# A change to a kernel

A Trainium2 kernel in raw Bass. Each change is traced through the code before it is run; then its result is given, and at the end why.

## The inputs

From the reference program:

~~~python
kernel_name = 'mk_audio_tower_d1_tok_audfeat512_r4_549df8'
~~~

The reference program's inputs, by name, type and shape:

~~~text
x: float32 [32, 1024, 48]
L0_tok_chan_w: float32 [64, 8]
L0_tok_chan_b: float32 [64, 8]
L0_tok_conv_w: float32 [128, 512, 8]
L0_tok_marker: float32 [128]
L0_attn_qkv_w: float32 [384, 128]
L0_attn_qkv_b: float32 [384]
L0_attn_out_w: float32 [128, 128]
L0_attn_out_b: float32 [128]
L0_ffn_Wg: float32 [128, 8]
L0_ffn_bg: float32 [8]
L0_ffn_W1: float32 [8, 128, 128]
L0_ffn_b1: float32 [8, 128]
L0_ffn_W2: float32 [8, 128, 128]
L0_ffn_b2: float32 [8, 128]
~~~

## The kernel

This version passes the check below. Parts that the changes do not touch are left out, as marked.

~~~python
from contextlib import ExitStack
import numpy as np
import concourse.bass as bass
from concourse import mybir
ALU = mybir.AluOpType
ACT = mybir.ActivationFunctionType
F32 = mybir.dt.float32
F32R = mybir.dt.float32r
I32 = mybir.dt.int32
AX = mybir.AxisListType
P = 128
BATCH, T_RAW, CHANS = 32, 1024, 48
PATCH, PER_CHAN, MAX_CHANS = 8, 8, 64
TOKENS = T_RAW // PATCH
HID = 128
HEADS, HD = 8, 16
EXPERTS = 8
KCH = PATCH * CHANS // P
GB = 4
GROUPS = BATCH // GB
GT = GB * TOKENS
TILES = BATCH + 1
MT = BATCH
EPS = 1e-5
SCALE = HD ** -0.5
XSLOTS = 4
EARLY = 5
COLS = {}
def _columns():
    at = 0
# ... lines 31 to 35 left out
        COLS[name] = (at, n)
        at += n
    return at
NCOLS = _columns()
def audio_tower_kernel(nc, xt, convw, consts, wqkv, wo, w1, w2, b2bd, out):
# ... lines 41 to 43 left out
    with ctx:
# ... lines 45 to 48 left out
        cst = sb("cst", [P, NCOLS])
        def const(name):
            at, n = COLS[name]
            return cst[:, at:at + n]
        conv_sb = sb("conv_sb", [P, KCH, PER_CHAN, HID])
        weff = sb("weff", [P, KCH, HID])
        cbw = sb("cbw", [P, KCH, HID])
        ones = sb("ones", [P, P])
        pe_bias = sb("pe_bias", [P, HID])
        x_sb = sb("x_sb", [P, XSLOTS, KCH, GT])
        h = sb("h", [P, TILES, HID])
        stats = sb("stats", [P, TILES, 6])
# ... lines 61 to 63 left out
        wqkv_sb = sb("wqkv_sb", [P, 5, HID])
        wo_sb = sb("wo_sb", [P, HID])
        ident_r = sb("ident_r", [P, P], F32R)
        ones_head = sb("ones_head", [P, 2, 32])
        xn = sb("xn", [P, 2, GB, HID])
        xnT = sb("xnT", [P, 2, GT])
        xnT_m = sb("xnT_m", [P, 1])
# ... lines 71 to 81 left out
        negm = [sb(f"negm{s}", [P, P], F32R) for s in range(2)]
# ... lines 83 to 91 left out
        km_pad = sb("km_pad", [P, P])
# ... lines 93 to 95 left out
        km_stack = sb("km_stack", [P, HEADS // 2, P], F32R)
        qm_shift = sb("qm_shift", [P, 2 * 120 + HEADS])
        vm_heads, bv_wide = cbw[:, 0, :], cbw[:, 1, :]
# ... lines 99 to 106 left out
        w1_sb = conv_flat[:, 0:EXPERTS * HID].rearrange("p (e n) -> p e n", e=EXPERTS)
        w2_sb = conv_flat[:, EXPERTS * HID:2 * EXPERTS * HID].rearrange("p (e n) -> p e n", e=EXPERTS)
        b2_sb = conv_flat[:, 2 * EXPERTS * HID:(2 * EXPERTS + GB) * HID].rearrange("p (b n) -> p b n", b=GB)
# ... lines 110 to 117 left out
        at = TILES * P
# ... lines 119 to 124 left out
        wgrpT = sb("wgrpT", [P, P])
        banks = ctx.enter_context(nc.psum_tensor("banks", [P, 8, 512], F32))
        def bank(n, k=1):
            return banks[:, n:n + k, :].rearrange("p a b -> p (a b)")
        consts_in = sem("consts_in")
        conv_in = sem("conv_in")
        weights_in = sem("weights_in")
        ffn_in = sem("ffn_in")
        x_in = [sem(f"x_in{s}") for s in range(XSLOTS)]
# ... lines 134 to 143 left out
        bias_sum = sem("bias_sum")
        setup_xn = sem("setup_xn")
        stats_done = sem("stats_done")
# ... lines 147 to 149 left out
        pe_bias_done = sem("pe_bias_done")
        weff_done = sem("weff_done")
        tok_done = sem("tok_done")
        h_done = sem("h_done")
# ... lines 154 to 156 left out
        xn_done = sem("xn_done")
        ready = {k: sem(f"{k}_ready") for k in ("xnT", "q", "qp", "k", "kp", "v", "smk", "out")}
        taken = {k: sem(f"{k}_taken") for k in ("xnT", "q", "qp", "k", "kp", "v", "smk", "out")}
        setup_ready = sem("setup_ready")
        setup_taken = sem("setup_taken")
        marker_set = sem("marker_set")
# ... lines 163 to 172 left out
        max_scored = sem("max_scored")
# ... lines 174 to 206 left out
        def groups(eng, step):
            step(0, 0)
            with eng.Fori(1, GROUPS - 4, 2) as g:
# ... lines 210 to 213 left out
        def between(steps, g, e):
            if isinstance(g, int) and g < 3 and e % 3 == 1:
# ... lines 216 to 218 left out
        def ffn_groups(eng, experts):
            for g in range(3):
                experts(g)
            with eng.Fori(3, GROUPS - 1, 1) as g:
                experts(g)
            experts(GROUPS - 1)
            experts(GROUPS, BATCH)
        def part(n):
            return slice(0, EARLY * GB) if n == 0 else slice(EARLY * GB, TILES)
        @block.sync
        def _(sp):
            sp.dma_start(cst[:, :], consts).then_inc(consts_in, 16)
            sp.dma_start(conv_sb[:, :, :, :], convw).then_inc(conv_in, 16)
            for g in range(XSLOTS):
# ... lines 233 to 245 stand in the diff
                    dst = parts_dram[bass.ds(g, 1), which].rearrange("g h a d n -> g a h d n")[0, part]
                    sp.dma_start(dst, split[:, 2 * which + part, :].bitcast(F32)).then_inc(parts_out[which], 16)
            def stack_q(g, s):
                for e in range(2):
                    for j in range(4):
                        row = P // 2 * e + HD * j
                        src = parts_dram[bass.ds(g, 1), 0].rearrange(
                            "g (r e) a d n -> g e a d r n", e=2)[0, e, j // 2]
                        dst = q_stack[s][row:row + HD, e:HEADS:2, :, :].rearrange("p r b t -> p r (b t)")
                        sp.dma_start(dst.bitcast(F32), src).then_inc(q_stacked[s], 16)
            def stack_k(g, s):
                for e in range(2):
                    src = parts_dram[bass.ds(g, 1), 1].rearrange("g (r e) a d n -> g e (a d) r n", e=2)[0, e]
                    for j in range(2):
                        row = P // 2 * e + 2 * HD * j
                        dst = k_stack[s][row:row + 2 * HD, :, :, :].rearrange("p r b t -> p r (b t)")
                        sp.dma_start(dst.bitcast(F32), src).then_inc(k_stacked[s], 16)
            def hold(signal, value):
                sp.wait_ge(signal, value)
                if not isinstance(value, int):
                    sp.sem_inc(sp_held, 1)
            def put_both(g):
                hold(q_split, g + 1)
                put(0, g)
                hold(k_split, g + 1)
                put(1, g)
            def stack_both(g, s, late):
                if late:
                    hold(scored, (g - 1) * GB)
                hold(parts_out[0], (g + 1) * 32)
                stack_q(g, s)
                hold(parts_out[1], (g + 1) * 32)
                stack_k(g, s)
# ... lines 279 to 285 stand in the diff
                    row = P // 2 * e + HD * j
                    sp.dma_start(km_rows[row:row + HD, :],
                                 km_dram.rearrange("(r e) d -> e d r", e=2)[e],
# ... lines 289 to 294 stand in the diff
                put_both(g + 1)
            with sp.Fori(2, GROUPS - 3, 2) as g:
                ahead(g, 0)
                ahead(g + 1, 1)
            ahead(GROUPS - 2, 0)
            stack_both(GROUPS - 1, 1, True)
            def store(g):
                sp.wait_ge(y_taken, (g + 1) * EXPERTS)
                sp.dma_start(out[bass.ds(g * GB, GB), 1:TOKENS + 1, :].rearrange("b t c -> t b c"),
                             h[:, bass.ds(g * GB, GB), :]).then_inc(stored, 16)
            with sp.Fori(0, GROUPS, 1) as g:
                store(g)
            sp.wait_ge(y_taken, (GROUPS + 1) * EXPERTS)
            sp.dma_start(out[:, 0, :], h[0:BATCH, MT, :]).then_inc(stored, 16)
            sp.wait_ge(stored, 16 * (GROUPS + 1))
        @block.gpsimd
        def _(pool):
            def hold(signal, value):
                pool.wait_ge(signal, value)
                if not isinstance(value, int):
# ... lines 315 to 317 left out
            def stage_a(g, s, first):
                hold(xn_done, g + 1)
                if first:
                    pool.wait_ge(marker_set, 1)
                pool.tensor_tensor(h[:, bass.ds(g * GB, GB), :], h[:, bass.ds(g * GB, GB), :],
                                   obias[:, :].rearrange("p (a n) -> p a n", a=1).to_broadcast([P, GB, HID]),
                                   ALU.add).then_inc(h_biased, 1)
                for which, halves in ((0, ("q", "qp")), (1, ("k", "kp"))):
                    x32 = q32[:, :, :] if which == 0 else k_all[:, bass.ds(g * GB, GB), :]
# ... lines 327 to 329 left out
                    hold(taken[halves[0]], g + 1)
                    hold(taken[halves[1]], g + 1)
                    if which == 0 and (not isinstance(g, int) or g >= 1):
                        hold(ready["smk"], g)
                    pool.tensor_tensor(x32, rope_a[:, which], rope_b[:, which],
                                       ALU.add).then_inc(rope_summed, 1)
                    hold(rope_summed, 2 * g + which + 1)
                    if not isinstance(g, int) or g >= 1:
# ... lines 338 to 343 left out
            def keep_v(g, s):
                hold(taken["v"], g + 1)
                pool.tensor_copy(v_all[:, bass.ds(g * GB, GB), :], v_fix[:, s]).then_inc(v_kept, 1)
# ... lines 347 to 352 left out
            def keep(g, s):
                hold(x2t_taken, g + 1)
                pool.tensor_copy(x2T[:, bass.ds(g * GT, GT)], xnT[:, s, :]).then_inc(x2_kept, 1)
            def regroup(g):
                if not isinstance(g, int) or g >= 1:
                    hold(wT_ready, g)
                pool.tensor_copy(wgrp[:, :].rearrange("p (b e) -> p b e", b=GB),
                                 gate[:, bass.ds(g * GB, GB), :]).then_inc(wgrp_done, 1)
# ... lines 361 to 372 left out
            pool.tensor_copy(x2T[:, GROUPS * GT:], xnT[:, 0, 0:P]).then_inc(x2_kept, 1)
# ... lines 374 to 378 left out
        def _(act):
            act.wait_ge(consts_in, 16)
            nc.scalar.copy(ident_r[:, :], const("ident")).then_inc(ident_r_done, 1)
            def take_x2(g):
# ... lines 383 to 387 left out
                nc.scalar.copy(xnT[:, s, :], bank(6)).then_inc(x2t_taken, 1)
            def take_xnT(g, s):
                act.wait_ge(ready["xnT"], g + 1)
                nc.scalar.copy(xnT[:, s, :], bank(6)).then_inc(taken["xnT"], 1)
            def take_v(g, s):
                act.wait_ge(ready["v"], g + 1)
                if not isinstance(g, int) or g >= 2:
                    act.wait_ge(v_kept, g - 1)
                nc.scalar.copy(v_fix[:, s], bank(7).rearrange("p (b n) -> p b n", b=GB)).then_inc(taken["v"], 1)
            def take_smk(g):
                act.wait_ge(ready["smk"], g + 1)
                nc.scalar.copy(smk_sb[:, bass.ds(g * GB, GB), :], bank(7).rearrange("p (b n) -> p b n", b=GB)[:, :, 0:HEADS]
                               ).then_inc(taken["smk"], 1)
            def exps(n, b, late):
# ... lines 402 to 408 left out
                at, _ = COLS["hide_high"]
# ... lines 410 to 442 left out
            def take_last_x2():
# ... lines 444 to 446 left out
                nc.scalar.copy(xnT[:, 0, 0:P], bank(6)[:, 0:P]).then_inc(x2t_taken, 1)
# ... lines 448 to 451 left out
            def gelu(n, e, cols, late):
# ... lines 453 to 455 left out
                else:
                    act.wait_ge(pv_done, BATCH)
                at, _ = COLS["b1"]
                nc.scalar.activation(hid[:, e % 2, 0:cols], bank(e % 2)[:, 0:cols], ACT.Gelu,
                                     bias=cst[:, at + e:at + e + 1]).then_inc(gelu_done, 1)
            def experts(g, cols=GT):
                static = isinstance(g, int)
                rows = GB * EXPERTS if cols == GT else EXPERTS
                for e in range(EXPERTS):
                    gelu(g * EXPERTS + e, e, cols, not static or g >= 1 or e >= 2)
                    if e == 1:
                        act.wait_ge(wT_ready, g + 1)
                        if not static or g >= 1:
                            act.wait_ge(b2_ready, g)
                        nc.scalar.copy(wgrpT[0:rows, 0:min(cols, P)],
                                       bank(5)[0:rows, 0:min(cols, P)]).then_inc(wT_taken, 1)
                    between(BETWEEN, g, e)
            ffn_groups(act, experts)
        @block.vector
        def _(dve):
            v = nc.vector
            links = [0]
            def link(ins):
# ... lines 479 to 533 stand in the diff
                t = [ln_tmp[:, c, 0:n] for c in range(5)]
                y = rstd[:, tiles]
                v.tensor_tensor(t[0], me, mo, ALU.add)
                v.tensor_tensor(t[1], me, mo, ALU.subtract)
                link(v.tensor_tensor(t[2], se, so, ALU.add))
                link(v.tensor_tensor(t[3], t[1], t[1], ALU.mult))
                link(v.scalar_tensor_tensor(out=t[1], in0=t[3], scalar=float(HID) / 4, in1=t[2],
                                            op0=ALU.mult, op1=ALU.add))
                link(v.tensor_scalar(t[4], t[1], 1.0 / HID, EPS, ALU.mult, ALU.add))
                link(v.tensor_scalar(y.bitcast(I32), t[4].bitcast(I32), -0.5, float(0x5f3759df),
                                     ALU.mult, ALU.add))
                for _ in range(3):
                    link(v.tensor_tensor(t[1], y, y, ALU.mult))
                    link(v.scalar_tensor_tensor(out=t[2], in0=t[1], scalar=-0.5, in1=t[4],
                                                op0=ALU.mult, op1=ALU.mult))
                    link(v.scalar_tensor_tensor(out=y, in0=t[2], scalar=1.5, in1=y,
# ... lines 550 to 565 stand in the diff
            v.tensor_tensor(qm[:, 1:2], bank(3)[:, 1:2], cst[:, bias_at + 2:bias_at + 3],
                            ALU.add).then_inc(km_set, 1)
            dve.wait_ge(km_set, 1)
            v.tensor_scalar(km_pad[:, :].rearrange("p (a n) -> p a n", a=4)[:, :, 0:HEADS],
                            const("headmask").rearrange("p (a h) -> p a h", a=1).to_broadcast([P, 4, HEADS]),
                            qm[:, 1:2], None, ALU.mult)
            v.tensor_scalar(qm_shift[:, 120:120 + HEADS], const("headmask"), qm[:, 0:1], None, ALU.mult)
            v.tensor_scalar(qm_tiled[:, :, :],
                            const("headmask").rearrange("p (a h) -> p a h", a=1).to_broadcast([P, 16, HEADS]),
                            qm[:, 0:1], None, ALU.mult)
            v.tensor_copy(vm_row[:, :], bank(3)[0:1, 128:256])
            at, _ = COLS["low_key"]
            low_key = cst[:, at:at + 1]
            link(v.tensor_tensor(vm_heads[:, :], bank(3)[:, 128:256], const("headrows"), ALU.mult))
            v.scalar_tensor_tensor(out=one_parts[:, :], in0=const("headrows"), scalar=low_key,
                                   in1=const("headrows"), op0=ALU.mult, op1=ALU.subtract)
            link(v.tensor_scalar(vm_hid[:, :], vm_heads[:, :], low_key, None, ALU.mult))
            v.tensor_tensor(vm_parts[:, :], vm_hid[:, :], vm_heads[:, :], ALU.subtract)
            at, _ = COLS["parity"]
            for e in range(2):
                v.tensor_scalar(wo_head[:, e, :], wo_sb[:, :], cst[:, at + e:at + e + 1], None, ALU.mult)
# ... lines 587 to 598 stand in the diff
                table = const("cos" if c % 2 == 0 else "sin")
                dst = (rope_a if c % 2 == 0 else rope_b)[:, c // 2]
                dve.wait_ge(ready[name], g + 1)
                if not isinstance(g, int) or g >= 1:
                    dve.wait_ge(rope_summed, 2 * g - 1 + c // 2)
                v.scalar_tensor_tensor(out=dst, in0=bank(bank_of).rearrange("p (b t) -> p b t", b=GB),
                                       scalar=cst[:, bias_at + c:bias_at + c + 1],
                                       in1=table.rearrange("p (a t) -> p a t", a=1).to_broadcast([P, GB, TOKENS]),
                                       op0=ALU.add, op1=ALU.mult).then_inc(taken[name], 1)
            def negmax_of(n, b, s, smk_ready, late):
                dve.wait_ge(max_scored, n + 1)
                v.tensor_reduce(negmax[:, b % 2, :], bank(0, 2).rearrange("p (h t) -> p h t", h=HEADS),
                                AX.X, ALU.max, negate=True).then_inc(row_max, 1)
                dve.wait_ge(row_max, n + 1)
                if smk_ready is not None:
                    dve.wait_ge(taken["smk"], smk_ready)
                if late:
                    dve.wait_ge(scored, n - 1)
                wide = [t.rearrange("p (a h) -> p a h", a=1).to_broadcast([P, 4, HEADS])
                        for t in (smk_sb[:, bass.ds(n, 1), :].rearrange("p a h -> p (a h)"),
                                  negmax[:, b % 2, :])]
                v.scalar_tensor_tensor(out=negm[b % 2][:, :].rearrange("p (a n) -> p a n", a=4)[:, :, 0:HEADS],
                                       in0=wide[0], scalar=-1.0, in1=wide[1], op0=ALU.mult, op1=ALU.min
# ... lines 622 to 626 left out
            def norm(n, b, s):
# ... lines 628 to 631 left out
                v.tensor_tensor(attT[:, s, b], od[:, 0:256].rearrange("p (e t) -> p e t", e=2),
                                rec[:, b % 2:b % 2 + 1, :].to_broadcast([P, 2, TOKENS]),
                                ALU.mult).then_inc(norm_done, 1)
            def take_out(g):
                dve.wait_ge(ready["out"], g + 1)
                dve.wait_ge(h_biased, g + 1)
                v.tensor_tensor(grp(h, g), bank(6).rearrange("p (b n) -> p b n", b=GB), grp(h, g),
                                ALU.add).then_inc(taken["out"], 1)
                dve.wait_ge(taken["out"], g + 2)
                for b in range(GB):
                    ins = v.bn_stats(stats[:, bass.ds(g * GB + b, 1), :].rearrange("p a n -> p (a n)"),
                                     h[:, bass.ds(g * GB + b, 1), :].rearrange("p a n -> p (a n)"))
                ins.then_inc(stats_done, 1)
            def stack_km():
                dve.wait_ge(km_in, 8 * 16)
                low, _ = COLS["low_row"]
                at, _ = COLS["row_parity"]
                link(v.tensor_scalar(km_hid[:, :], km_rows[:, :], cst[:, low:low + 1], None, ALU.mult))
                link(v.tensor_tensor(km_parts[:, :], km_rows[:, :], km_hid[:, :], ALU.subtract))
                for r in range(HEADS // 2):
                    ins = v.tensor_scalar(
                        km_stack[:, r, :].rearrange("p (a n) -> p a n", a=4)[:, :, 2 * r:2 * r + 2],
# ... lines 654 to 666 stand in the diff
            def x2(g):
                s = g % 2
                if g >= 2:
                    dve.wait_ge(x2t_ready, g - 1)
                else:
                    dve.wait_ge(ready["xnT"], GROUPS)
                for b in range(GB):
                    ins = normalize(xn[:, s, b, :], g * GB + b)
                ins.then_inc(x2n_done, 1)
            def take_logits(g, n=GB):
                dve.wait_ge(logits_ready, g + 1)
                v.tensor_tensor(logits[:, g * GB:g * GB + n, :],
                                bank(7)[:, 0:n * P].rearrange("p (b e) -> p b e", b=n)[:, :, 0:EXPERTS],
                                const("bg").rearrange("p (a e) -> p a e", a=1).to_broadcast([P, n, EXPERTS]),
                                ALU.add).then_inc(logits_taken, 1)
            def wide(t):
                n = t.shape[-1]
                return t.rearrange("p (n a) -> p n a", a=1).to_broadcast([P, n, EXPERTS])
            def best(scores, top, pick, tmp, t):
                n = t.stop - t.start
                rank = const("rank").rearrange("p (a e) -> p a e", a=1).to_broadcast([P, n, EXPERTS])
                link(v.tensor_reduce(top, scores, AX.X, ALU.max))
                link(v.tensor_tensor(tmp, scores, wide(top), ALU.is_equal))
                link(v.tensor_tensor(tmp, tmp, rank, ALU.mult))
                link(v.tensor_reduce(gs[:, 7, t], tmp, AX.X, ALU.max))
                link(v.tensor_tensor(pick, tmp, wide(gs[:, 7, t]), ALU.is_equal))
            def gates_up_to_gap(n):
# ... lines 694 to 696 left out
                link(v.scalar_tensor_tensor(out=gt[:, 3, t], in0=gt[:, 0, t], scalar=-3.0e38,
                                            in1=logits[:, t, :], op0=ALU.mult, op1=ALU.add))
                best(gt[:, 3, t], gs[:, 1, t], gt[:, 1, t], gt[:, 2, t], t)
                v.tensor_tensor(gs[:, 2, t], gs[:, 1, t], gs[:, 0, t], ALU.subtract).then_inc(gap_done, 1)
            def gates_from_gap(n):
                t = part(n)
                dve.wait_ge(gap_exp, n + 1)
                link(v.tensor_scalar(gs[:, 4, t], gs[:, 3, t], 1.0, None, ALU.add))
                link(v.reciprocal(gs[:, 5, t], gs[:, 4, t]))
                link(v.tensor_tensor(gs[:, 6, t], gs[:, 5, t], gs[:, 3, t], ALU.mult))
                v.tensor_tensor(gt[:, 2, t], gt[:, 0, t], wide(gs[:, 5, t]), ALU.mult)
                link(v.tensor_tensor(gt[:, 3, t], gt[:, 1, t], wide(gs[:, 6, t]), ALU.mult))
                v.tensor_tensor(gate[:, t, :], gt[:, 2, t], gt[:, 3, t], ALU.add).then_inc(gate_done, 1)
                dve.wait_ge(gate_done, n + 1)
            def dve_step(g, s):
# ... lines 712 to 722 left out
                if static and g == GROUPS - 2:
                    dve.wait_ge(stats_done, GROUPS + g - 1)
# ... lines 725 to 727 left out
                if last:
                    dve.wait_ge(stats_done, GROUPS + g - 1)
# ... lines 730 to 768 left out
            for half in range(2):
                link(v.tensor_reduce(mq[:, half, 0:1], bank(7)[:, 256 * half:256 * half + P + 1], AX.X, ALU.max))
                v.tensor_scalar(mq[:, half, 1:2], mq[:, half, 0:1], -SCALE, None,
                                ALU.mult).then_inc(mq_max, 1)
            gates_from_gap(0)
            def last_scales():
                dve.wait_ge(stats_done, 2 * GROUPS)
                layernorm_scales((GROUPS - 2) * GB, 2 * GB)
                x2(6)
            def marker_norm():
                for half in range(2):
                    dve.wait_ge(mq_exp, half + 1)
                    link(v.reciprocal(mq[:, half, 3:4], mq[:, half, 2:3]))
                    v.tensor_scalar(pmq[:, half, :], pmq[:, half, :], mq[:, half, 3:4], None,
                                    ALU.mult).then_inc(mq_norm, 1)
# ... lines 784 to 788 left out
            def marker_heads():
                dve.wait_ge(mq_step, 4)
                link(v.tensor_tensor(mq_sel[:, :, :],
                                     bank(7)[:, 0:BATCH * HEADS].rearrange("p (b h) -> p b h", b=BATCH),
                                     const("headmask").rearrange("p (a h) -> p a h", a=1)
                                     .to_broadcast([P, BATCH, HEADS]), ALU.mult))
                v.tensor_reduce(attT_m[:, :], mq_sel[:, :, :], AX.X, ALU.add).then_inc(mq_att, 1)
            def marker_residual():
                dve.wait_ge(mq_step, 5)
                link(v.tensor_tensor(h[0:BATCH, MT, :], bank(6)[0:BATCH, 0:HID], h[0:BATCH, MT, :], ALU.add))
                link(v.bn_stats(stats[:, MT, :], h[:, MT, :]))
                layernorm_scales(MT, 1)
                dve.wait_ge(x2t_ready, GROUPS - 1)
                normalize(xn[:, 0, 0, :], MT).then_inc(x2n_done, 1)
# ... lines 803 to 807 left out
            def add_y(m, e, g, tiles, rows):
                dve.wait_ge(y_ready, m + 1)
                for b in range(tiles):
                    t = h[0:rows, bass.ds(g * GB + b, 1), :].rearrange("p a n -> p (a n)")
                    w = gate[0:rows, bass.ds(g * GB + b, 1), e]
                    ins = v.scalar_tensor_tensor(out=t, in0=bank(2 + e % 2)[0:rows, b * P:b * P + P],
                                                 scalar=w, in1=t, op0=ALU.mult, op1=ALU.add)
                ins.then_inc(y_taken, 1)
                dve.wait_ge(y_taken, m + 1)
            def add_experts(g, cols=GT):
                tiles, rows = (GB, P) if cols == GT else (1, BATCH)
                for e in range(EXPERTS):
                    add_y(g * EXPERTS + e, e, g, tiles, rows)
                    between(BETWEEN, g, e)
                    if e == 3:
                        dve.wait_ge(b2_ready, g + 1)
                        t = h[0:rows, bass.ds(g * GB, tiles), :]
                        v.tensor_tensor(t, bank(4)[0:rows, 0:tiles * P].rearrange("p (b n) -> p b n", b=tiles),
                                        t, ALU.add).then_inc(b2_taken, 1)
                        dve.wait_ge(b2_taken, g + 1)
            ffn_groups(dve, add_experts)
        @block.tensor
        def _(pe):
# ... lines 831 to 841 stand in the diff
                for b in range(GB):
                    for j in range(KCH):
# ... lines 844 to 861 stand in the diff
                    pe.wait_ge(taken["kp"], g)
                if not isinstance(g, int) or g >= 3:
                    pe.wait_ge(taken["out"], g - 2)
                for b in range(GB):
                    ins = nc.tensor.transpose(bank(6)[:, b * P:(b + 1) * P], xn[:, s, b, :], ident)
                ins.then_inc(ready["xnT"], 1)
            def project(name, g, s):
                if name in ("q", "qp"):
                    pe.wait_ge(taken["xnT"], g + 1)
                if name == "q" and (not isinstance(g, int) or g >= 1):
                    pe.wait_ge(taken["v"], g)
                if name in ("k", "kp"):
                    pe.wait_ge(taken[{"k": "q", "kp": "qp"}[name]], g + 1)
                c = ("q", "qp", "k", "kp").index(name)
                mm(bank(7 if c % 2 == 0 else 6), wqkv_sb[:, c, :], xnT[:, s, :], start=True,
                   stop=True).then_inc(ready[name], 1)
            def project_v(g, s):
                pe.wait_ge(taken["smk"], g + 1)
                for b in range(GB):
                    ins = mm(bank(7)[:, b * P:(b + 1) * P], xnT[:, s, b * P:(b + 1) * P], wqkv_sb[:, 4, :],
                             start=True, stop=True)
                ins.then_inc(ready["v"], 1)
            def marker_scores(g):
                pe.wait_ge(taken["k"], g + 1)
                pe.wait_ge(q_split, g + 1)
                for b in range(GB):
                    ins = mm(bank(7)[:, b * P:(b + 1) * P], q32[:, b, :], km_pad[:, :],
                             start=True, stop=True)
                ins.then_inc(ready["smk"], 1)
            def project_out(g, s, x2_before=0):
                pe.wait_ge(norm_done, (g + 1) * GB)
                if isinstance(g, int) and g == GROUPS - 1:
                    pe.wait_ge(taken["out"], g + 1)
                elif x2_before:
                    pe.wait_ge(x2t_taken, x2_before)
                else:
                    pe.wait_ge(taken["kp"], g + 4)
                for b in range(GB):
                    for e in range(2):
                        ins = mm(bank(6)[:, b * P:(b + 1) * P], attT[:, s, b, e, :], wo_head[:, e, :],
                                 start=(e == 0), stop=(e == 1))
                ins.then_inc(ready["out"], 1)
# ... lines 904 to 913 left out
            def score(n, b, s):
# ... lines 915 to 918 left out
                for r in range(HEADS // 2):
                    at = r % 2 * 2 * P
# ... lines 921 to 930 left out
                for hd in range(HEADS):
                    ins = mm(mk, km_stack[:, hd // 2, :], q_stack[s][:, hd, b, :], start=False,
                             stop=(hd == HEADS - 1))
                ins.then_inc(scored, 1)
            def weigh(n, b, s):
# ... lines 936 to 938 left out
                mm(od[:, 0:256].rearrange("p (e t) -> p e t", e=2), vm_parts[:, :],
                   pmk_parts[:, b % 2:b % 2 + 1, :].to_broadcast([P, 2, TOKENS]), start=True, stop=False)
                for r in range(HEADS // 2):
                    mm(od[32 * r:32 * r + 32, 0:256], v_fix[:, s, b, 32 * r:32 * r + 32],
                       probs[:, b % 2, 2 * r:2 * r + 2, :].rearrange("p e t -> p (e t)"),
                       start=False, stop=True)
                mm(od[:, 256:384], one_parts[:, :], pmk_parts[:, b % 2, :], start=True, stop=False)
                for e in range(2):
                    for r in range(HEADS // 2):
                        ins = mm(od[32 * r:32 * r + 32, 256:384], ones_head[:, e, :],
                                 probs[:, b % 2, 2 * r + e, :], start=False, stop=(e == 1))
                ins.then_inc(pv_done, 1)
            def x2(g, before=None, count=None):
# ... lines 952 to 957 left out
                for b in range(GB):
                    ins = nc.tensor.transpose(bank(6)[:, b * P:(b + 1) * P], xn[:, s, b, :], ident)
                ins.then_inc(x2t_ready, 1)
            wg_at, _ = COLS["wg"]
            def gate_logits(g, before=None, tiles=GB):
                s = g % 2
                pe.wait_ge(x2t_taken, g + 1)
                if g == 0:
                    pe.wait_ge(taken["v"], GROUPS)
                else:
                    pe.wait_ge(logits_taken, g)
                if before is not None:
                    pe.wait_ge(*before)
                for b in range(tiles):
                    ins = mm(bank(7)[:, b * P:(b + 1) * P], xnT[:, s, b * P:(b + 1) * P],
                             cst[:, wg_at:wg_at + P], start=True, stop=True)
                ins.then_inc(logits_ready, 1)
            def landed(g, s):
# ... lines 976 to 990 stand in the diff
            def step(g, s):
                static = isinstance(g, int)
                first = static and g == 0
                ahead = not (static and g + 2 >= GROUPS)
                last = static and g == GROUPS - 1
                n = g * GB
                score(n, 0, s)
                if not first:
                    weigh(n - 1, GB - 1, 1 - s)
                score_max(n + 2, 2, s, None)
                if ahead:
                    transposes(g + 2, s)
                if not last:
                    project_v(g + 1, 1 - s)
                else:
                    x2(2, taken["out"], g)
# ... lines 1007 to 1009 left out
                if ahead:
                    project("q", g + 2, s)
                    project("qp", g + 2, s)
                elif not last:
                    x2(0, taken["out"], g)
# ... lines 1015 to 1021 left out
                if ahead:
                    project("k", g + 2, s)
                    project("kp", g + 2, s)
# ... lines 1025 to 1044 left out
            for half in range(2):
                at = 256 * half
# ... lines 1047 to 1070 left out
            def marker_out():
                pe.wait_ge(mq_att, 1)
                mm(bank(6)[0:BATCH, 0:HID], attT_m[:, :], wo_sb[:, :], start=True, stop=True).then_inc(mq_step, 1)
            def last_x2():
                pe.wait_ge(x2n_done, GROUPS + 1)
                nc.tensor.transpose(bank(6)[:, 0:P], xn[:, 0, 0, :], ident).then_inc(x2t_ready, 1)
# ... lines 1077 to 1081 left out
            pe.wait_ge(ffn_in, 48)
# ... lines 1083 to 1095 left out
            def gates_up(g, tiles, rows, late):
# ... lines 1097 to 1101 left out
                idn = ident if tiles == GB else cst[0:BATCH, COLS["ident"][0]:COLS["ident"][0] + BATCH]
                mm(bank(5)[0:tiles * EXPERTS, 0:rows], src, idn, start=True, stop=True).then_inc(wT_ready, 1)
# ... lines 1104 to 1131 left out
def kernel(**inputs):
# ... lines 1133 to 1173 left out
    b2bd = np.zeros((P, GB, HID), f)
# ... lines 1175 to 1189 left out
~~~

## The check

Each version is built for the chip and then run in the instruction-level simulator with its race detector on. The run must end, and the outputs must be finite and agree with the reference within bounds. A version can fail by a data race, a semaphore race, a deadlock, NaN or inf, wrong values, a read of memory that it has not written, or a refusal by the build. The simulator fills memory that was never written with NaN and refuses most reads of bytes that still belong to an earlier tile.

## Change 1, to the kernel above

~~~diff
--- before.py
+++ after.py
@@ -233,13 +233,11 @@
                 sp.dma_start(x_sb[:, g, :, :], xt[g]).then_inc(x_in[g], 16)
             sp.dma_start(wqkv_sb[:, :, :], wqkv).then_inc(weights_in, 16)
             sp.dma_start(wo_sb[:, :], wo).then_inc(weights_in, 16)
-            for g in range(XSLOTS, GROUPS):
+            def x_again(g):
                 sp.wait_ge(tok_done, g - XSLOTS + 1)
                 sp.dma_start(x_sb[:, g - XSLOTS, :, :], xt[g]).then_inc(x_in[g - XSLOTS], 16)
-            sp.wait_ge(weff_done, 2)
-            sp.dma_start(w1_sb[:, :, :], w1).then_inc(ffn_in, 16)
-            sp.dma_start(w2_sb[:, :, :], w2).then_inc(ffn_in, 16)
-            sp.dma_start(b2_sb[:, :, :], b2bd).then_inc(ffn_in, 16)
+            x_again(XSLOTS)
+            x_again(XSLOTS + 1)
             sp.wait_ge(pool_memsets, 2)
             def put(which, g):
                 for part in range(2):
@@ -279,7 +277,9 @@
             sp.wait_ge(km_set, 1)
             sp.dma_start(km_dram, qm[:, 1:2]).then_inc(km_out, 16)
             put_both(0)
+            x_again(XSLOTS + 2)
             stack_both(0, 0, False)
+            x_again(XSLOTS + 3)
             sp.wait_ge(km_out, 16)
             for e in range(2):
                 for j in range(4):
@@ -289,6 +289,10 @@
                                  allow_slow_non_contiguous=True).then_inc(km_in, 16)
             put_both(1)
             stack_both(1, 1, False)
+            sp.wait_ge(weff_done, 2)
+            sp.dma_start(w1_sb[:, :, :], w1).then_inc(ffn_in, 16)
+            sp.dma_start(w2_sb[:, :, :], w2).then_inc(ffn_in, 16)
+            sp.dma_start(b2_sb[:, :, :], b2bd).then_inc(ffn_in, 16)
             put_both(2)
             def ahead(g, s):
                 stack_both(g, s, True)
@@ -479,55 +483,6 @@
                 links[0] += 1
                 ins.then_inc(dve_chain, 1)
                 dve.wait_ge(dve_chain, links[0])
-            v.memset(ones[:, :], 1.0).then_inc(h_done, 1)
-            v.memset(km_pad[:, :], 0.0).then_inc(taken["out"], 1)
-            v.memset(qm_shift[:, :], 0.0).then_inc(h_done, 1)
-            v.memset(wgrpT[:, :], 0.0)
-            v.memset(km_stack[:, :, :].bitcast(F32), 0.0)
-            for s in range(2):
-                v.memset(negm[s][:, :].bitcast(F32), 0.0)
-            link(v.memset(ones_head[:, :, :], 0.0))
-            for e in range(2):
-                v.memset(ones_head[:, e, HD * e:HD * e + HD], 1.0)
-            v.memset(h[:, MT, :], 0.0).then_inc(memsets_done, 1)
-            dve.wait_ge(memsets_done, 1)
-            dve.wait_ge(consts_in, 16)
-            dve.wait_ge(conv_in, 16)
-            for table, acc in (("cb", cbw), ("cw", weff)):
-                at, _ = COLS[table]
-                for d in range(PER_CHAN):
-                    for j in range(KCH):
-                        c = at + j * PER_CHAN + d
-                        w = cst[:, c:c + 1]
-                        if d == 0:
-                            ins = v.tensor_scalar(acc[:, j, :], conv_sb[:, j, d, :], w, None, ALU.mult)
-                        else:
-                            ins = v.scalar_tensor_tensor(out=acc[:, j, :], in0=conv_sb[:, j, d, :], scalar=w,
-                                                         in1=acc[:, j, :], op0=ALU.mult, op1=ALU.add)
-                    if d < PER_CHAN - 1:
-                        link(ins)
-                ins.then_inc(weff_done, 1)
-            dve.wait_ge(bias_sum, 1)
-            v.tensor_tensor(pe_bias[:, :], bank(2)[:, 0:HID], const("pe"), ALU.add).then_inc(pe_bias_done, 1)
-            dve.wait_ge(pe_bias_done, 1)
-            at, _ = COLS["marker"]
-            link(v.tensor_copy(h[0:BATCH, MT, :], cst[0:BATCH, at:at + HID]))
-            link(v.bn_stats(stats[:, MT, :], h[:, MT, :]))
-            def grp(t, g):
-                return t[:, bass.ds(g * GB, GB), :]
-            def tok(g, s):
-                dve.wait_ge(tok_done, g + 1)
-                v.tensor_tensor(grp(h, g), bank(s).rearrange("p (b n) -> p b n", b=GB),
-                                pe_bias[:, :].rearrange("p (a n) -> p a n", a=1).to_broadcast([P, GB, HID]),
-                                ALU.add).then_inc(h_done, 1)
-                dve.wait_ge(h_done, g + 3)
-                for b in range(GB):
-                    ins = v.bn_stats(stats[:, bass.ds(g * GB + b, 1), :].rearrange("p a n -> p (a n)"),
-                               h[:, bass.ds(g * GB + b, 1), :].rearrange("p a n -> p (a n)"))
-                ins.then_inc(stats_done, 1)
-            with dve.Fori(0, GROUPS - 1, 2) as g:
-                tok(g, 0)
-                tok(g + 1, 1)
             def layernorm_scales(first, n):
                 tiles = bass.ds(first, n)
                 me, se, mo, so = (stats[:, tiles, c] for c in (1, 2, 4, 5))
@@ -550,16 +505,73 @@
                                                 op0=ALU.add, op1=ALU.mult))
                 link(v.scalar_tensor_tensor(out=shift[:, tiles], in0=t[0], scalar=-0.5, in1=y,
                                             op0=ALU.mult, op1=ALU.mult))
-            dve.wait_ge(stats_done, GROUPS)
-            layernorm_scales(0, TILES)
             def normalize(dst, n):
                 return v.tensor_scalar(dst, h[:, bass.ds(n, 1), :].rearrange("p a n -> p (a n)"),
                                        rstd[:, bass.ds(n, 1)], shift[:, bass.ds(n, 1)], ALU.mult, ALU.add)
+            v.memset(ones[:, :], 1.0).then_inc(h_done, 1)
+            v.memset(km_pad[:, :], 0.0).then_inc(taken["out"], 1)
+            v.memset(qm_shift[:, :], 0.0).then_inc(h_done, 1)
+            v.memset(wgrpT[:, :], 0.0)
+            v.memset(km_stack[:, :, :].bitcast(F32), 0.0)
+            for s in range(2):
+                v.memset(negm[s][:, :].bitcast(F32), 0.0)
+            link(v.memset(ones_head[:, :, :], 0.0))
+            for e in range(2):
+                v.memset(ones_head[:, e, HD * e:HD * e + HD], 1.0)
+            v.memset(h[:, MT, :], 0.0).then_inc(memsets_done, 1)
+            dve.wait_ge(memsets_done, 1)
+            dve.wait_ge(consts_in, 16)
+            at, _ = COLS["marker"]
+            link(v.tensor_copy(h[0:BATCH, MT, :], cst[0:BATCH, at:at + HID]))
+            link(v.bn_stats(stats[:, MT, :], h[:, MT, :]))
+            layernorm_scales(MT, 1)
             normalize(xn[:, 1, 0, :], MT).then_inc(setup_xn, 1)
+            dve.wait_ge(conv_in, 16)
+            for table, acc in (("cw", weff), ("cb", cbw)):
+                at, _ = COLS[table]
+                for d in range(PER_CHAN):
+                    for j in range(KCH):
+                        c = at + j * PER_CHAN + d
+                        w = cst[:, c:c + 1]
+                        if d == 0:
+                            ins = v.tensor_scalar(acc[:, j, :], conv_sb[:, j, d, :], w, None, ALU.mult)
+                        else:
+                            ins = v.scalar_tensor_tensor(out=acc[:, j, :], in0=conv_sb[:, j, d, :], scalar=w,
+                                                         in1=acc[:, j, :], op0=ALU.mult, op1=ALU.add)
+                    if d < PER_CHAN - 1:
+                        link(ins)
+                ins.then_inc(weff_done, 1)
+            dve.wait_ge(bias_sum, 1)
+            v.tensor_tensor(pe_bias[:, :], bank(2)[:, 0:HID], const("pe"), ALU.add).then_inc(pe_bias_done, 1)
+            dve.wait_ge(pe_bias_done, 1)
+            def grp(t, g):
+                return t[:, bass.ds(g * GB, GB), :]
+            def make_xn(g, s):
+                if not isinstance(g, int) or g >= 2:
+                    dve.wait_ge(ready["xnT"], g - 1)
+                for b in range(GB):
+                    ins = normalize(xn[:, s, b, :], g * GB + b)
+                ins.then_inc(xn_done, 1)
+            def tok(g, s):
+                dve.wait_ge(tok_done, g + 1)
+                v.tensor_tensor(grp(h, g), bank(s).rearrange("p (b n) -> p b n", b=GB),
+                                pe_bias[:, :].rearrange("p (a n) -> p a n", a=1).to_broadcast([P, GB, HID]),
+                                ALU.add).then_inc(h_done, 1)
+                dve.wait_ge(h_done, g + 3)
+                for b in range(GB):
+                    ins = v.bn_stats(stats[:, bass.ds(g * GB + b, 1), :].rearrange("p a n -> p (a n)"),
+                               h[:, bass.ds(g * GB + b, 1), :].rearrange("p a n -> p (a n)"))
+                ins.then_inc(stats_done, 1)
+            tok(0, 0)
+            tok(1, 1)
+            dve.wait_ge(stats_done, 2)
+            layernorm_scales(0, 2 * GB)
+            make_xn(0, 0)
+            make_xn(1, 1)
             dve.wait_ge(setup_ready, 1)
             v.tensor_copy(xnT_m[:, :], bank(3)[:, 0:1]).then_inc(setup_taken, 1)
             bias_at, _ = COLS["bias"]
-            v.tensor_scalar(bv_wide[:, :], ones[:, :], cst[:, bias_at + 4:bias_at + 5], None,
+            v.tensor_scalar(bv_wide, ones[:, :], cst[:, bias_at + 4:bias_at + 5], None,
                             ALU.mult).then_inc(setup_taken, 1)
             dve.wait_ge(setup_ready, 2)
             v.tensor_tensor(qm[:, 0:1], bank(3)[:, 0:1], cst[:, bias_at:bias_at + 1], ALU.add)
@@ -587,12 +599,6 @@
             v.tensor_tensor(obias[:, :], bank(3)[:, 256:384], const("ob"), ALU.add).then_inc(marker_set, 1)
             dve.wait_ge(marker_set, 1)
             v.tensor_tensor(h[0:BATCH, MT, :], h[0:BATCH, MT, :], obias[0:BATCH, :], ALU.add)
-            def make_xn(g, s):
-                if not isinstance(g, int) or g >= 2:
-                    dve.wait_ge(ready["xnT"], g - 1)
-                for b in range(GB):
-                    ins = normalize(xn[:, s, b, :], g * GB + b)
-                ins.then_inc(xn_done, 1)
             def take(name, g):
                 c = ("q", "qp", "k", "kp").index(name)
                 bank_of = {"q": 7, "qp": 6, "k": 7, "kp": 6}[name]
@@ -654,13 +660,23 @@
                         cst[:, at:at + 2].rearrange("p (a e) -> p a e", a=1).to_broadcast([P, 4, 2]),
                         km_parts[:, r:r + 1].bitcast(F32), None, ALU.mult)
                 ins.then_inc(km_stacked, 1)
-            make_xn(0, 0)
-            make_xn(1, 1)
-            for name in ("q", "qp", "k", "kp"):
-                take(name, 0)
+            tok(2, 0)
+            take("q", 0)
+            take("qp", 0)
+            tok(3, 1)
+            take("k", 0)
+            take("kp", 0)
+            tok(4, 0)
+            tok(5, 1)
+            take("q", 1)
+            take("qp", 1)
+            tok(6, 0)
+            take("k", 1)
+            take("kp", 1)
+            tok(7, 1)
+            dve.wait_ge(stats_done, GROUPS)
+            layernorm_scales(2 * GB, BATCH - 2 * GB)
             make_xn(2, 0)
-            for name in ("q", "qp", "k", "kp"):
-                take(name, 1)
             stack_km()
             negmax_of(0, 0, 0, 1, False)
             negmax_of(1, 1, 0, None, False)
@@ -831,11 +847,10 @@
             mm = nc.tensor.matmul
             pe.wait_ge(memsets_done, 1)
             pe.wait_ge(consts_in, 16)
+            ident = const("ident")
+            pe.wait_ge(setup_xn, 1)
+            nc.tensor.transpose(bank(3)[:, 0:P], xn[:, 1, 0, :], ident).then_inc(setup_ready, 1)
             pe.wait_ge(weff_done, 1)
-            for j in range(KCH):
-                ins = mm(bank(2)[:, 0:HID], ones[:, :], cbw[:, j, :], start=(j == 0), stop=(j == KCH - 1))
-            ins.then_inc(bias_sum, 1)
-            pe.wait_ge(weff_done, 2)
             def tok(g, slot, landed):
                 pe.wait_ge(x_in[slot], landed)
                 pe.wait_ge(h_done, g + 1)
@@ -844,18 +859,21 @@
                         ins = mm(bank(slot % 2)[:, b * P:(b + 1) * P], x_sb[:, slot, j, b * P:(b + 1) * P],
                                  weff[:, j, :], start=(j == 0), stop=(j == KCH - 1))
                 ins.then_inc(tok_done, 1)
-            with pe.Fori(0, GROUPS - XSLOTS + 1, XSLOTS) as g:
-                for slot in range(XSLOTS):
-                    tok(g + slot, slot, g * (16 // XSLOTS) + 16)
-            ident = const("ident")
-            pe.wait_ge(setup_xn, 1)
-            nc.tensor.transpose(bank(3)[:, 0:P], xn[:, 1, 0, :], ident).then_inc(setup_ready, 1)
-            pe.wait_ge(setup_taken, 2)
-            pe.wait_ge(weights_in, 32)
-            mm(bank(3)[:, 0:1], wqkv_sb[:, 0, :], xnT_m[:, 0:1], start=True, stop=True)
-            mm(bank(3)[:, 1:2], wqkv_sb[:, 2, :], xnT_m[:, 0:1], start=True, stop=True)
-            mm(bank(3)[:, 128:256], xnT_m[:, 0:1].to_broadcast([P, P]), wqkv_sb[:, 4, :], start=True, stop=True)
-            mm(bank(3)[:, 256:384], bv_wide[:, :], wo_sb[:, :], start=True, stop=True).then_inc(setup_ready, 1)
+            def tok_static(g):
+                tok(g, g % XSLOTS, 16 * (g // XSLOTS + 1))
+            tok_static(0)
+            tok_static(1)
+            pe.wait_ge(weff_done, 2)
+            for j in range(KCH):
+                ins = mm(bank(2)[:, 0:HID], ones[:, :], cbw[:, j, :], start=(j == 0), stop=(j == KCH - 1))
+            ins.then_inc(bias_sum, 1)
+            def setup():
+                pe.wait_ge(setup_taken, 2)
+                pe.wait_ge(weights_in, 32)
+                mm(bank(3)[:, 0:1], wqkv_sb[:, 0, :], xnT_m[:, 0:1], start=True, stop=True)
+                mm(bank(3)[:, 1:2], wqkv_sb[:, 2, :], xnT_m[:, 0:1], start=True, stop=True)
+                mm(bank(3)[:, 128:256], xnT_m[:, 0:1].to_broadcast([P, P]), wqkv_sb[:, 4, :], start=True, stop=True)
+                mm(bank(3)[:, 256:384], bv_wide, wo_sb[:, :], start=True, stop=True).then_inc(setup_ready, 1)
             def transposes(g, s):
                 pe.wait_ge(xn_done, g + 1)
                 if not isinstance(g, int) or g >= 1:
@@ -976,15 +994,27 @@
                 if isinstance(g, int):
                     return 16 * NQ * (g // 2 + 1), 16 * NK * (g // 2 + 1)
                 return (g - s) * (8 * NQ) + 16 * NQ, (g - s) * (8 * NK) + 16 * NK
+            tok_static(2)
+            setup()
+            transposes(0, 0)
+            tok_static(3)
+            project("q", 0, 0)
+            project("qp", 0, 0)
+            tok_static(4)
+            project("k", 0, 0)
+            project("kp", 0, 0)
+            tok_static(5)
+            pe.wait_ge(marker_set, 1)
+            marker_scores(0)
+            project_v(0, 0)
+            transposes(1, 1)
+            tok_static(6)
+            for name in ("q", "qp", "k", "kp"):
+                project(name, 1, 1)
+            tok_static(7)
+            marker_scores(1)
             pe.wait_ge(ident_r_done, 1)
-            pe.wait_ge(marker_set, 1)
-            for g in range(2):
-                transposes(g, g)
-                for name in ("q", "qp", "k", "kp"):
-                    project(name, g, g)
-                marker_scores(g)
-                if g == 0:
-                    project_v(0, 0)
+            pe.wait_ge(h_done, GROUPS + 2)
             score_max(0, 0, 0, landed(0, 0))
             score_max(1, 1, 0, None)
             pe.wait_ge(km_stacked, 1)
~~~

### Trace

1. Hunks in diff order:
- SP loads: x groups 4 to 7 (`x_sb`, `x_in`) become `x_again` calls. Groups 4 and 5 go out at once, 6 after `put_both(0)`, 7 after `stack_both(0, 0, False)`.
- SP FFN loads (`w1_sb`, `w2_sb`, `b2_sb`, `ffn_in`) move behind `stack_both(1, 1, False)`.
- DVE: `layernorm_scales` and `normalize` are defined first. The marker tile is normalized before the conv weights. `weff` is built before `cbw`. `tok` 0 and 1 run, then scales for 8 tiles, then `make_xn` 0 and 1. `bv_wide[:, :]` becomes `bv_wide`.
- DVE: `tok(2..7)` interleave with `take`; scales for tiles 8 to 31 and `make_xn(2, 0)` follow.
- PE: the marker transpose comes first, then tok 0 and 1, the bias sum, and tok 2 to 7 among the projections. The `ident_r_done` wait moves, and `h_done >= GROUPS + 2` is new.

2. Marker on DVE. `memsets_done` covers `h[:, MT, :]`. The copy and `bn_stats` are both linked, so their results have landed. In `layernorm_scales(MT, 1)`, t[0] and t[1] carry no link themselves, but the linked `t[2]` follows them on the strict-FIFO engine before t[1] is read. `y` and `shift` are linked. `normalize` therefore reads finished `rstd` and `shift` at tile 32, and `bass.ds(32, 1)` is in bounds for TILES = 33. The later scale calls cover tiles 0 to 7 and 8 to 31 (24 tiles), so every tile is scaled and `ln_tmp` at widths 8 and 24 is below its former 33.

3. `weff_done` order. Tables run ("cw", weff), then ("cb", cbw). PE waits 1 before tok reads `weff` and 2 before the bias matmul reads `cbw`. Both counters match the swap. SP still waits 2 before overwriting `conv_sb`, when both tables have read it.

4. Does `make_xn(1, 1)` overwrite `xn[:, 1, 0, :]` before the marker transpose has read it? Its wait on `setup_ready` comes only afterwards. But DVE has already passed `dve.wait_ge(bias_sum, 1)`, and PE issues the `bias_sum` matmul after the transpose. The Trainium skill's TensorE page says matmuls, of which a transpose is one form, start and complete in program order, so the read is finished. `tok_done >= 2` gives the same order again. Closed.

5. `bv_wide` is `cbw[:, 1, :]`, rewritten after `bias_sum`, hence after the bias matmul read `cbw`. `vm_heads`, `cbw[:, 0, :]`, is written later still. The name is already a 2-D [P, HID] view, so dropping the slice changes nothing.

6. tok counters. `h_done` gets 2 from memsets, then 3 to 10 from DVE tok 0 to 7. PE tok(0) wants 1, tok(1) wants 2, tok(2) wants 3 and tok(7) wants 8. Each reuse of bank 0 or 1 waits for DVE tok two groups earlier: tok(2) in bank 0 wants DVE tok(0). DVE `h_done >= g + 3` is 3 for g = 0 and 10 for g = 7. The new `pe.wait_ge(h_done, 10)` protects banks 0 and 1 before `score_max`.

7. x slots. `tok_static(3)` waits `x_in[3] >= 16`; `tok_static(4)` waits `x_in[0] >= 32`; `tok_static(7)` waits `x_in[3] >= 32`. `x_again(4)` waits `tok_done >= 1` and `x_again(7)` waits 4. Since tok g-4 had already waited for the first 16, only one DMA per semaphore is in flight, which meets the DMA page's warning on sharing.

8. Is there a cycle? PE order: tok2, setup, transposes 0, tok3, q0, qp0, tok4, k0, kp0, tok5, smk0, v0, transposes 1, tok6, q1, qp1, k1, kp1, tok7, smk1. DVE order: tok0, tok1, xn, setup takes, marker set, tok2, q0, qp0, tok3, k0, kp0, tok4, tok5, q1, qp1, tok6, k1, kp1, tok7.
- PE tok2 needs DVE tok0, which needs only PE tok0 and the bias sum. PE `setup()` needs `setup_taken` 2; DVE reaches it after PE tok1.
- PE tok4 needs `h_done` 5, DVE tok2, which needs PE tok2. DVE tok3 needs PE tok3, issued before q0. PE k0 needs `taken["q"]` 1.
- PE tok5 needs `h_done` 6, DVE tok3, placed before `take("k", 0)`. PE tok6 needs 7, DVE tok4, which follows kp0.
- DVE tok5 needs PE tok5, behind `h_done` 6. DVE `take("q", 1)` needs PE q1 behind tok6, already allowed by DVE tok4.
- DVE tok6 needs PE tok6. PE tok7 needs `h_done` 8, DVE tok5. DVE tok7 comes last and needs PE tok7, issued before smk1.
No engine waits forward here.

9. Does SP block x6? `x_again(6)` follows `put_both(0)`, which holds for `k_split` 1. That needs k0 and kp0 taken and Pool's stage 0, all before PE tok6. `x_again(7)` adds `parts_out` of group 0, DMA completions only. PE tok7 comes after kp1. `put_both(1)` follows both x loads, so group 1's splits cannot hold them. The SP wait on `km_set` needs PE `setup()`, whose tok2 uses an initial slot. No cycle.

10. Pool, earlier than before. `stage_a(0)` adds `obias` to `h` tiles 0 to 3 after `xn_done` 1 and `marker_set`. DVE `make_xn(0, 0)` has finished reading them, and their `bn_stats` lies before `stats_done` 2. The later toks write tiles 8 to 31; Pool touches group 2 only after `xn_done` 3, which is `make_xn(2, 0)`. That call waits `ready["xnT"] >= 1`, and its scales come after `stats_done` 8. `take_out` increments of `stats_done` all come later, so counts of GROUPS + g - 1 hold. `rope_summed` waits for group 1 are 1 and 2, which Pool gives from group 0 alone.

11. PE operands. `setup()` waits `weights_in` 32 before the first projection. `marker_scores(0)` reads `km_pad` behind the moved `marker_set` wait. `project_v(0)` waits `taken["smk"]` 1. The projection, smk and v order is as before, so the unseen ACT take sequence meets the same sequence of ready counts. `ident_r_done` is still waited before `score_max`; the f32 `ident` transposes need only `consts_in`.

12. Overlap of lifetimes. `x_sb` and `weff` now live into group 1's projections. Does some unseen view share their bytes with a buffer written by then? Printed lines place `vm_heads` and `bv_wide` in `cbw`, and w1, w2 and b2 in `conv_flat`. The homes of `vm_hid`, `vm_parts`, `x2T` and the gate arrays are left out; `x2T` and the gates are first written long after tok7 in any case. Nothing printed puts an early-written buffer in `weff` or `x_sb`; this stays a residual risk.

13. FFN loads. PE waits `ffn_in` 48 before the experts. The loads follow DMAs SP reaches without needing them, and `put_both(2)` follows. The destination is dead after `weff_done` 2.

14. Weighing. No printed line yields a race, cycle or unwritten read. The riskiest new access is the `make_xn(1, 1)` write over the marker's `xn[:, 1, 0, :]`, closed by `dve.wait_ge(bias_sum, 1)` with PE program order. The remaining doubt is an unseen alias of `weff` or `x_sb`. The forecast is that the version passes.

Verdict before the run: it passes the check (chance of passing: 80 in 100).

### Result

The version passed the check.

## Why change 1 passed

A near version failed with a data race:

~~~text
PsumBankConflict: PSUM bank conflict (core 0): DVE READ(banks) and the earlier PE WRITE(banks) both use PSUM bank 1, partitions 0-31, and nothing orders them: the earlier instruction is PE instruction #140 and engine DVE is only synchronized with PE instructions through #128.
Prior Instruction I-3043 :  PE Matmult out=[dt.float32@banks_set+896:[[4096, 128], [1, 128]]] in=[dt.float32r@k_stack0_set+1536:[[2048, 128], [1, 128]], dt.float32r@q_stack0_set+3584:[[4096, 128], [1, 128]]] start_tensor_calc=True stop_tensor_calc=True tile_size=(128, 128) tile_position=(0, 0)  update:S[max_scored]++1
[cut]
~~~

From that version to this one:

~~~diff
--- before.py
+++ after.py
@@ -1015,4 +1015,5 @@
             marker_scores(1)
             pe.wait_ge(ident_r_done, 1)
+            pe.wait_ge(h_done, GROUPS + 2)
             score_max(0, 0, 0, landed(0, 0))
             score_max(1, 1, 0, None)
~~~

The weakest place is PSUM banks 0 and 1 where the token products end and scoring begins. DVE `tok(7, 1)` reads `bank(1)` and comes last among the interleaved takes. On PE, `score_max(0, 0, 0, landed(0, 0))` follows and also writes the low banks.

The earlier waits do not order that read. `marker_scores(1)` waits `taken["k"]` at 2, and DVE raises it in `take("k", 1)`, before `tok(7, 1)`. The stacked operands of group 0 do not depend on tok 7.

The closing line is `pe.wait_ge(h_done, GROUPS + 2)`. Two memsets plus eight tok adds give exactly 10, and the tenth increment completes with tok 7's read of bank 1.

The near version lacks only that line. Its message names a PE write at `banks_set+896`, inside bank 1 (elements 512 to 1023), that updates `max_scored`, against a DVE read ordered with PE only through #128 while the write is #140. The DVE instruction is not printed; it is likely the add of `tok(7, 1)`.

Before the change, every DVE tok preceded `make_xn`, so the `xn_done` wait in `transposes` protected the banks.

The deciding rule is in the message: two engines on one bank and partitions must be ordered. The Trainium skill's PSUM page agrees and says the chip does not arbitrate such a collision.

The trace in hindsight. The forecast was right. Step 6 decided it: it counted `h_done` to 10 and said the new wait "protects banks 0 and 1 before `score_max`", which the near run bears out. Step 14 named the write over the marker's `xn` as the riskiest access instead, though that one is closed too, by `bias_sum` and PE order.

Step 1 is loose where it says that groups 4 and 5 "go out at once": `x_again` still waits for `tok_done` at 1 and at 2, and step 7 gives the first of these waits. Step 12 rested partly on left-out lines, for the homes of `x2T` and the gate arrays, and step 11 on the unseen ACT sequence. The pass settles these doubts for the simulator only; behaviour on a chip is not run.

To carry over. When a consumer of shared PSUM banks is moved later and interleaved with other work, check that the next user of those banks on another engine waits for the last moved read, for example by a count that is reached only once this read has completed.
